# A change to a kernel

A Trainium2 kernel in Tile. Each change is traced through the code before it is run; then its result is given, and at the end why.

## The inputs

From the reference program:

~~~python
kernel_name = 'mk_gnn_ffn_d1_gnn_r8_d2da37'
~~~

The reference program's inputs, by name, type and shape:

~~~text
x: float32 [6250, 256]
src: int32 [200000]
dst: int32 [200000]
L0_gnn_W1: float32 [256, 256]
L0_gnn_b1: float32 [256]
L0_gnn_W2: float32 [256, 256]
L0_gnn_b2: float32 [256]
L0_gnn_W3: float32 [256, 256]
L0_gnn_b3: float32 [256]
L0_ffn_attention_mask: float32 [8, 1, 1, 512]
L0_ffn_wr: float32 [256, 1]
L0_ffn_br: float32 [1]
L0_ffn_w1: float32 [256, 1024]
L0_ffn_b1: float32 [1024]
L0_ffn_w2: float32 [1024, 256]
L0_ffn_b2: float32 [256]
~~~

## The kernel

This version passes the check below. Parts that the changes do not touch are left out, as marked.

~~~python
from contextlib import ExitStack
from math import ceil, sqrt
import concourse.bass as bass
import concourse.tile as tile
from concourse import mybir
from concourse.bass import ds
from concourse._compat import with_exitstack
FP = mybir.dt.float32
FR = mybir.dt.float32r
F16 = mybir.dt.float16
BF = mybir.dt.bfloat16
I32 = mybir.dt.int32
U16 = mybir.dt.uint16
AF = mybir.ActivationFunctionType
AX = mybir.AxisListType
OP = mybir.AluOpType
PSUM = bass.MemoryType.PSUM
DRAM = bass.MemoryType.DRAM
P = 128
# ... lines 20 to 25 left out
NT = (N + P - 1) // P
NP = NT * P
# ... lines 28 to 37 left out
RC = 200
RN = E // RC
K = 12
WMAX = 4
# ... lines 42 to 47 left out
BANK = 512
# ... lines 49 to 51 left out
def windows():
    banks = []
    for t in range(DENSE):
        n = P
        best = None
        for width in (4, 3, 2):
            made = []
            for d in range(0, n, width):
                w = min(width, n - d)
                a = t * P + d
                made.append((a, w, chunks_of(a, a + w)))
# ... lines 63 to 66 left out
        per = BANK // (NT * width)
        banks.append([made[i : i + per] for i in range(0, len(made), per)])
    return banks
BANKS = windows()
# ... lines 71 to 75 left out
SD = ceil(len(SLOTS) / P)
CHUNKS = [(t, k, n) for t in range(DENSE, NT) for n in [chunks_of(t * P, t * P + P)] for k in range(n)]
SC = SD + ceil(len(CHUNKS) / P)
SLOTS += [None] * (SD * P - len(SLOTS)) + [(t * P, P, k) for t, k, _ in CHUNKS]
SLOTS += [None] * (SC * P - len(SLOTS))
TILES = [[slot[0] // P for slot in SLOTS[c : c + P] if slot] for c in range(0, SC * P, P)]
SPAN = max(max(t) - min(t) for t in TILES) + 1
TILE0 = [min(min(t), NT - SPAN) for t in TILES]
WIDTHS = sorted({bank[0][1] for t in BANKS for bank in t}) + [P]
# ... lines 85 to 104 left out
):
    nc = tc.nc
    keep = ctx.enter_context(tc.tile_pool(name="keep", bufs=1))
    dram = ctx.enter_context(tc.tile_pool(name="c_dram", bufs=1, space=DRAM))
    work = ctx.enter_context(tc.tile_pool(name="c_work", bufs=2))
    small = ctx.enter_context(tc.tile_pool(name="c_small", bufs=4))
    ps_t = ctx.enter_context(tc.tile_pool(name="c_ps_t", bufs=2, space=PSUM))
    rows = dram.tile([NP, 2 * D + 1], FP, name="c_rows")
    counts = dram.tile([DENSE, P, NT * P], F16, name="counts")
# ... lines 114 to 118 left out
    b1p = build.enter_context(tc.tile_pool(name="b1p", bufs=1))
    codes = b1p.tile([P, 2, SD * P], F16, name="codes")
    hots = ExitStack()
    b2p = hots.enter_context(tc.tile_pool(name="b2p", bufs=2))
    f3p = hots.enter_context(tc.tile_pool(name="f3p", bufs=2))
    raws = ExitStack()
    raw = raws.enter_context(tc.tile_pool(name="raw", bufs=1)).tile([P, NT, D], FP, name="raw")
    at = b1p.tile([P, SC], I32, name="at")
    plan_sb = b1p.tile([P, 3 + SPAN, SC], FP, name="plan_sb")
    front = ExitStack()
    f1p = front.enter_context(tc.tile_pool(name="f1p", bufs=1, side="right"))
    f2p = front.enter_context(tc.tile_pool(name="f2p", bufs=2, side="right"))
    f4p = front.enter_context(tc.tile_pool(name="f4p", bufs=8, side="right"))
    ps_f = front.enter_context(tc.tile_pool(name="ps_f", bufs=2, space=PSUM))
    ps_x = front.enter_context(tc.tile_pool(name="ps_x", bufs=4, space=PSUM))
    ordered = {mybir.EngineType.PE, mybir.EngineType.Activation, mybir.EngineType.DVE, mybir.EngineType.Pool}
    guard = ExitStack()
    guard.enter_context(tc.manual_schedule(engines=ordered))
    XG = 7
    dst_rows = dst.rearrange("(r c) -> r c", c=RC)
    HP = 125
    HC = RN // HP
    head_i = f1p.tile([HP, HC], I32, name="head_i")
    with nc.allow_non_contiguous_dma(reason="the first of each row"):
        nc.sync.dma_start(head_i, dst_rows[:, 0:1].rearrange("(j p) one -> p (j one)", p=HP))
    def load_x(a):
        xt = f2p.tile([P, XG, D], FP, name="c_xt", bufs=3)
        full = XG if a + XG < NT else XG - 1
        nc.sync.dma_start(xt[:, :full, :], x[a * P : (a + full) * P, :].rearrange("(t p) d -> p t d", p=P))
        if full < XG:
            nc.vector.memset(xt[96:, full, :], 0.0)
            nc.sync.dma_start(xt[:LAST, full, :], x[(NT - 1) * P :, :])
        return xt
    xts = {a: load_x(a) for a in (0, XG)}
    diff_i = keep.tile([P, P], I32, name="c_diff_i")
    nc.gpsimd.iota(diff_i, pattern=[[1, P]], base=0, channel_multiplier=-1)
    up_i = keep.tile([P, P], I32, name="up_i")
    nc.gpsimd.iota(up_i, pattern=[[1, P]], base=0, channel_multiplier=0)
    node_i = keep.tile([P, NT], I32, name="c_node_i")
    nc.gpsimd.iota(node_i, pattern=[[P, NT]], base=0, channel_multiplier=1)
    up_w = b1p.tile([P, NT * WMAX, 2], F16, name="up_w")
    up_l = b1p.tile([P, P, 2], F16, name="up_l")
    nc.gpsimd.iota(up_w, pattern=[[1, NT * WMAX], [0, 2]], base=1, channel_multiplier=0, allow_small_or_imprecise_dtypes=True)
    nc.gpsimd.iota(up_l, pattern=[[1, P], [0, 2]], base=0, channel_multiplier=0, allow_small_or_imprecise_dtypes=True)
    ones = keep.tile([P, P], FP, name="ones")
    nc.vector.memset(ones, 1.0)
    for name, past in (("dst", NOWHERE), ("src", 0)):
        p_end = small.tile([P, 1], I32, name=f"past_{name}")
        nc.vector.memset(p_end, past)
        nc.sync.dma_start(ends[name][E:, :], p_end)
    for name, t_in in (("dst", dst), ("src", src)):
        nc.sync.dma_start(ends[name][:E, 0].rearrange("(a b) -> a b", a=16), t_in.rearrange("(a b) -> a b", a=16))
    ident = keep.tile([P, P], FP, name="c_ident")
    nc.vector.tensor_scalar(ident, diff_i, 0.0, None, op0=OP.is_equal)
    above = keep.tile([P, P], FP, name="c_above")
    nc.vector.tensor_scalar(above, diff_i, 0.0, None, op0=OP.is_gt)
    upto_here = f1p.tile([P, P], FP, name="upto_here")
    nc.vector.tensor_scalar(upto_here, diff_i, 0.0, None, op0=OP.is_ge)
    up_f = keep.tile([P, P], FP, name="up_f")
    nc.vector.tensor_copy(up_f, up_i)
    node_f = keep.tile([P, NT], FP, name="node_f")
    nc.vector.tensor_copy(node_f, node_i)
    after_f = f1p.tile([P, NT], FP, name="after_f")
    nc.vector.tensor_scalar(after_f, node_i, 1.0, None, op0=OP.add)
    up1 = f1p.tile([P, P], FP, name="up1")
    nc.vector.tensor_scalar(up1, diff_i, 1.0, None, op0=OP.is_equal)
    last = f1p.tile([P, P], FP, name="last")
    nc.vector.tensor_scalar(last, diff_i, float(1 - P), None, op0=OP.is_equal)
    ident_h = keep.tile([P, P], F16, name="c_ident_h")
    nc.vector.tensor_copy(ident_h, ident)
    ident_r = keep.tile([P, P], FR, name="c_ident_r")
    nc.vector.tensor_copy(ident_r, ident)
    up_h = keep.tile([P, P], F16, name="up_h")
    nc.vector.tensor_scalar(up_h, up_i, 1.0, None, op0=OP.add)
    digits = keep.tile([P, len(DIGITS), DMAX], I32, name="digits")
    for i, (shift, n) in enumerate(DIGITS):
        nc.vector.tensor_scalar(digits[:, i, :n], up_i[:, 1 : n + 1], shift, None, op0=OP.logical_shift_left)
    wg_sb = {}
    bg_sb = {}
    def load_w(i, pool, queue):
        wg_sb[i] = pool.tile([P, KD, D], FP, name=f"c_wg{i}", bufs=1)
        queue.dma_start(wg_sb[i], w_g[i].rearrange("(k p) f -> p k f", p=P))
    def load_b(i, pool, queue):
        bg_sb[i] = pool.tile([P, D], FP, name=f"c_bg{i}", bufs=1)
        queue.dma_start(bg_sb[i], b_g[i][None, :].to_broadcast([P, D]))
    load_w(0, f1p, nc.scalar)
# ... lines 205 to 211 stand in the diff
    key = keep.tile([P, NT], FP, name="key")
    nc.vector.memset(key, LOWEST)
    deg = keep.tile([P, NT], FP, name="c_deg")
    dinv = keep.tile([P, NT], FP, name="c_dinv")
    source = keep.tile([P, (SC - SD) * P], I32, name="source")
    local = keep.tile([P, (SC - SD) * P], F16, name="local")
    bad = keep.tile([P, 2 + len(WIDTHS)], FP, name="bad")
    nc.vector.memset(bad, 0.0)
    def rsqrt(r, v, n):
        nc.scalar.activation(r, v, AF.Sqrt)
        refine(r, v, n)
    def refine(r, v, n):
        nc.vector.reciprocal(r, r)
        e = small.tile([P, NT], FP, name="c_newton")[:, :n]
        nc.vector.tensor_mul(e, r, r)
        nc.vector.tensor_mul(e, e, v)
        nc.vector.tensor_scalar(e, e, -0.5, 1.5, op0=OP.mult, op1=OP.add)
        nc.vector.tensor_mul(r, r, e)
    def turn(z):
        pt = ps_t.tile([P, 2, D], FP, name="c_pt")
        for k in range(KD):
            nc.tensor.transpose(pt[:, 0, k * P : (k + 1) * P], z[:, k * P : (k + 1) * P], ident)
        return pt
    def columns(pt, func):
        zt = work.tile([P, KD, P], FP, name="c_zt")
        nc.scalar.activation(zt, pt[:, 0, :].rearrange("p (k d) -> p k d", k=KD), func)
        return zt
    def times(pt, zt, w_sb):
        for k in range(KD):
            nc.tensor.matmul(pt[:, 1, :], zt[:, k, :], w_sb[:, k, :], start=(k == 0), stop=(k == KD - 1))
        return pt[:, 1, :]
    halves_i = f1p.tile([HP, 2, HC], I32, name="halves_i")
    nc.vector.tensor_scalar(halves_i[:, 0, :], head_i, P - 1, None, op0=OP.bitwise_and)
    nc.vector.tensor_scalar(halves_i[:, 1, :], head_i, 7, None, op0=OP.logical_shift_right)
    halves_f = f1p.tile([HP, 2, HC], FP, name="halves_f")
    nc.vector.tensor_copy(halves_f, halves_i)
    hot_h = []
    for i, n in ((0, P), (1, NT)):
        made = f1p.tile([HP, HC, n], BF, name=f"hot_h{i}")
        nc.vector.tensor_tensor(
            made, up_f[:HP, None, :n].to_broadcast([HP, HC, n]), halves_f[:, i, :, None].to_broadcast([HP, HC, n]), op=OP.is_equal
        )
        hot_h.append(made)
    ps_h = ps_f.tile([P, NT], FP, name="ps_f")
    for j in range(HC):
        nc.tensor.matmul(ps_h, hot_h[0][:, j, :], hot_h[1][:, j, :], start=(j == 0), stop=(j == HC - 1))
    here = f1p.tile([P, NT], FP, name="heads_here")
    nc.vector.tensor_copy(here, ps_h)
    ps_l = ps_f.tile([P, 2, NT], FP, name="ps_f")
    nc.tensor.matmul(ps_l[:, 0, :], upto_here, here, start=True, stop=True)
    nc.tensor.matmul(ps_l[:, 1, :], ones, here, start=True, stop=True)
    of_tile = f1p.tile([P, NT], FP, name="of_tile")
    nc.vector.tensor_copy(of_tile, ps_l[:, 1, :])
    c1 = f1p.tile([P, NT], FP, name="c1")
    nc.vector.tensor_tensor_scan(c1, ones[:, :NT], of_tile, 0.0, op0=OP.mult, op1=OP.add)
    nc.vector.tensor_sub(c1, c1, of_tile)
    nc.vector.tensor_add(c1, c1, ps_l[:, 0, :])
    nc.vector.tensor_scalar(c1, c1, -1.0, 0.0, op0=OP.add, op1=OP.max)
    r_i = f1p.tile([P, NT], I32, name="r_i")
    nc.vector.tensor_copy(r_i, c1)
    c2 = f1p.tile([P, NT], FP, name="c2")
    def fetch_rows(a):
        found = []
        for c in range(a, a + XG):
            row = f4p.tile([P, RC], I32, name="row")
            nc.gpsimd.indirect_dma_start(
                out=row, out_offset=None, in_=dst_rows,
                in_offset=bass.IndirectOffsetOnAxis(ap=r_i[:, c : c + 1], axis=0),
            )
            found.append(row)
        return found
    def seek(c, row):
        junk = f2p.tile([P, RC], BF, name="junk_r")
        nc.vector.tensor_scalar(
            junk, row.bitcast(U16)[:, ::2], after_f[:, c : c + 1], None,
            op0=OP.is_lt, op1=OP.add, accum_out=c2[:, c : c + 1],
        )
    mvs = {}
    def spread_of(t):
        a, j = t // XG * XG, t % XG
        if j == 0:
            mvs[a] = small.tile([P, XG, 2], FP, name="c_mv7")
        st = small.tile([P, 6], FP, name="c_bn")
        nc.vector.bn_stats(st, xts[a][:, j, :])
        nc.vector.bn_aggr(mvs[a][:, j, :], st)
    def roots(a):
        var = small.tile([P, XG], FP, name="c_var7")
        nc.vector.tensor_scalar(var, mvs[a][:, :, 1], EPS, None, op0=OP.add)
        rstd = small.tile([P, XG], FP, name="c_rstd7")
        nc.scalar.activation(rstd, var, AF.Sqrt)
        return var, rstd
    def scales(a, var, rstd):
        refine(rstd, var, XG)
        off = small.tile([P, XG], FP, name="c_off7")
        nc.vector.scalar_tensor_tensor(off, mvs[a][:, :, 0], -1.0, rstd, op0=OP.mult, op1=OP.mult)
        return rstd, off
    def in_order(i):
        OC = 400
        SR = E // (4 * OC)
        here = f2p.tile([P, OC], I32, name="here")[:SR, :]
        then = f2p.tile([P, OC], I32, name="then")[:SR, :]
        a = i * SR * OC
        nc.sync.dma_start(here, dst[a : a + SR * OC].rearrange("(p c) -> p c", p=SR))
        nc.sync.dma_start(then, ends["dst"][a + 1 : a + SR * OC + 1, 0].rearrange("(p c) -> p c", p=SR))
        down = f2p.tile([P, OC], BF, name="down")[:SR, :]
        downs = small.tile([P, 1], FP, name="c_downs")[:SR, :]
        nc.vector.tensor_tensor(down, here, then, op=OP.is_gt)
        nc.vector.tensor_reduce(downs, down, axis=AX.X, op=OP.add)
        nc.vector.tensor_add(bad[:SR, 0:1], bad[:SR, 0:1], downs)
    flow = {}
    def normal(t, rstd, off):
        a, j = t // XG * XG, t % XG
        z = f2p.tile([P, D], FP, name="c_z", bufs=4)
        nc.scalar.activation(z, xts[a][:, j, :], AF.Identity, scale=rstd[:, j : j + 1], bias=off[:, j : j + 1])
        pt = ps_x.tile([P, 2, D], FP, name="ps_x")
        for k in range(KD):
            nc.tensor.transpose(pt[:, 0, k * P : (k + 1) * P], z[:, k * P : (k + 1) * P], ident)
        flow[t] = pt
    def product(t):
        if t >= 0:
            times(flow[t], columns(flow[t], AF.Copy), wg_sb[0])
    def stored(t):
        if t >= 0:
            nc.scalar.activation(raw[:, t, :], flow.pop(t)[:, 1, :], AF.Copy)
    for t in range(XG):
        spread_of(t)
    scaled = scales(0, *roots(0))
    for a in range(0, NT, XG):
        found = fetch_rows(a)
        if a + XG < NT:
            for t in range(a + XG, a + 2 * XG):
                spread_of(t)
            root = roots(a + XG)
        for t in range(a, a + XG):
            normal(t, *scaled)
            product(t - 1)
            stored(t - 2)
            seek(t, found[t - a])
            if t == a + 1 and a + 2 * XG < NT:
                xts[a + 2 * XG] = load_x(a + 2 * XG)
        if a + XG < NT:
            scaled = scales(a + XG, *root)
        if 0 < a <= 4 * XG:
            in_order(a // XG - 1)
# ... lines 356 to 396 stand in the diff
    hl = hl_pool.tile([P, NT, 2, D], FR, name="hl")
    lay = ExitStack()
    later = {}
    ps_a = lay.enter_context(tc.tile_pool(name="c_ps_a", bufs=2, space=PSUM))
    steps = []
    behind = []
    def at_start(n, work, *args):
        behind.append((len(steps) + n, 0, work, args))
    def at_end(n, work, *args):
        behind.append((len(steps) + n, 1, work, args))
    def run(end):
        due = [w for w in behind if w[0] <= len(steps) and w[1] == end]
        behind[:] = [w for w in behind if w not in due]
        for _, _, work, args in due:
            work(*args)
    def next_step():
        run(1)
        steps.append(None)
        run(0)
    def finish():
        while behind:
            next_step()
    def onward(layer, t, pa):
        xt = None
        if layer == 2:
            n = P if t < NT - 1 else LAST
            xt = later["2"].tile([P, D], FP, name="c_xt2", bufs=4)
            if n < P:
                nc.vector.memset(xt[96:, :], 0.0)
            nc.sync.dma_start(xt[:n, :], x[t * P : t * P + n, :])
        at_end(1, total, layer, t, pa, xt)
    def total(layer, t, pa, xt):
        z = later["l2"].tile([P, D], FP, name="c_z3", bufs=3)
        nc.vector.scalar_tensor_tensor(z, pa[:, :D], dinv[:, t : t + 1], bg_sb[layer], op0=OP.mult, op1=OP.add)
        nc.vector.scalar_tensor_tensor(z, pa[:, D:], dinv[:, t : t + 1], z, op0=OP.mult, op1=OP.add)
        if layer < 2:
            at_start(2, turned, layer, t, z)
        else:
            residual(t, z, xt)
    def turned(layer, t, z):
        at_end(0, positive, layer, t, turn(z))
    def positive(layer, t, pt):
        at_start(2, multiplied, layer, t, pt, columns(pt, AF.Relu))
    def multiplied(layer, t, pt, zt):
        at_end(0, sent_on, layer, t, times(pt, zt, wg_sb[layer + 1]))
    def sent_on(layer, t, pm):
        h = later["l2"].tile([P, D], FP, name="c_h")
        nc.scalar.activation(h, pm, AF.Copy, scale=dinv[:, t : t + 1])
        nc.scalar.dma_start(sent[layer + 1][t * P : (t + 1) * P, :], h)
    def residual(t, z, xt):
        nc.vector.tensor_add(z, z, xt)
        st = small.tile([P, 6], FP, name="c_bn")
        nc.vector.bn_stats(st, z)
        mv = small.tile([P, 2], FP, name="c_mv")
        nc.vector.bn_aggr(mv, st)
        var = small.tile([P, 1], FP, name="c_var")
        nc.vector.tensor_scalar(var, mv[:, 1:2], EPS, None, op0=OP.add)
        at_end(1, rooted, t, z, mv, var)
    def rooted(t, z, mv, var):
        rstd = small.tile([P, 1], FP, name="c_rstd")
        nc.scalar.activation(rstd, var, AF.Sqrt)
        at_end(1, normalised, t, z, mv, var, rstd)
    def normalised(t, z, mv, var, rstd):
        refine(rstd, var, 1)
        ys = later["2"].tile([P, 2 * D + 1], FP, name="ys")
        more = small.tile([P, 2], FP, name="c_more")
        nc.vector.tensor_scalar(more[:, 0:1], rstd, 1.0, None, op0=OP.add)
        nc.vector.scalar_tensor_tensor(more[:, 1:2], mv[:, 0:1], -1.0, rstd, op0=OP.mult, op1=OP.mult)
        nc.vector.tensor_scalar(ys[:, :D], z, mv[:, 0:1], rstd, op0=OP.subtract, op1=OP.mult)
        junk = later["2"].tile([P, D], FP, name="junk_w")
        weight = small.tile([P, 1], FP, name="c_weight")
        nc.vector.scalar_tensor_tensor(junk, ys[:, :D], 1.0, wr_sb, op0=OP.mult, op1=OP.mult, accum_out=weight)
        nc.vector.tensor_add(ys[:, 2 * D :], weight, br_sb)
        n = P if t < NT - 1 else LAST
# ... lines 471 to 481 left out
    def fetch(layer, b):
# ... lines 483 to 486 left out
        for j in range(min(GB, len(CHUNKS) - b * GB)):
            i = b * GB + j
            out_j = messages[b][:, j].rearrange("p two d -> p (two d)") if layer == 0 else messages[b][:, j, :]
            nc.gpsimd.indirect_dma_start(
                out=out_j, out_offset=None, in_=sent[layer],
                in_offset=bass.IndirectOffsetOnAxis(ap=source[:, i : i + 1], axis=0),
# ... lines 493 to 512 left out
    def add_set(layer, b):
        pick, half = halves.pop(b)
        for j in range(min(GB, len(CHUNKS) - b * GB)):
# ... lines 516 to 518 left out
            nc.tensor.matmul(
                open_sums[t], pick[:, j, :], half[:, j].rearrange("p two d -> p (two d)"), start=(k == 0), stop=False
            )
            if k == of - 1:
                nc.tensor.matmul(
                    open_sums[t], ident_r, hl[:, t].rearrange("p two d -> p (two d)"), start=False, stop=True
# ... lines 525 to 537 left out
    ps_b = hots.enter_context(tc.tile_pool(name="ps_b", bufs=2, space=PSUM))
    later["g"] = hots.enter_context(tc.tile_pool(name="ps_g1", bufs=2, space=PSUM))
    hot = {}
    def one_hot(s):
        n = min(K, SD * P - s)
        assert {s // P, (s + n - 1) // P} <= columns_made
        wide = NT * max(WIDTH[s : s + K])
        made = []
        for up, cols, code, name in ((up_w, wide, codes[:, 0, s : s + n], "hot_w"), (up_l, P, codes[:, 1, s : s + n], "hot_l")):
            rows_k = b2p.tile([P, K // 2, up.shape[1], 2], F16, name=name)
            nc.vector.tensor_tensor(
                rows_k[:, : n // 2, :cols, :],
                up[:, None, :cols, :].to_broadcast([P, n // 2, cols, 2]),
                code.rearrange("p (k two) -> p k two", two=2)[:, :, None, :].to_broadcast([P, n // 2, cols, 2]),
                op=OP.is_equal,
            )
            made.append(rows_k)
        return made
    def count_bank(strip, t, bank, s):
        pb = ps_b.tile([P, BANK], FP, name="ps_b")
        at_c = 0
        for node, width, chunks in bank:
            for c in range(chunks):
                k = s % K
                if k == 0:
                    hot[s] = hot.pop(s, None) or one_hot(s)
                if k == K // 4 and s - k + K < len(WIDTH):
                    hot[s - k + K] = one_hot(s - k + K)
# ... lines 566 to 572 left out
                if k == K - 1:
                    hot.pop(s - K)
# ... lines 575 to 577 left out
        while i < len(bank):
# ... lines 579 to 581 left out
            nc.scalar.activation(
                strip[:, :, d0 : d0 + n * width].rearrange("p h (a j) -> p h a j", j=width),
# ... lines 584 to 589 left out
    def counted(strip, t):
        if MOST[t] * P >= EXACT:
            top = small.tile([P, 1], FP, name="top")
            large = max(a - t * P + w for bank in BANKS[t] for a, w, n in bank if n * P >= EXACT)
            nc.vector.tensor_reduce(top, strip[:, :, :large], axis=AX.XY, op=OP.max)
            nc.vector.tensor_scalar(top, top, float(EXACT), None, op0=OP.is_ge)
            nc.vector.tensor_add(bad[:, 1:2], bad[:, 1:2], top)
        nc.vector.tensor_add(strip[:, t, :], strip[:, t, :], ident_h)
        nc.sync.dma_start(counts[t], strip.rearrange("p h d -> p (h d)"))
    def piece_of(layer, counts_7, i):
        piece = later["l3"].tile([P, PIECE, P], FR, name="piece")
        if layer is None or i not in CASTS[layer]:
# ... lines 602 to 605 left out
    def add_up(pa, piece, i, parts, sources=range(NT // PIECE)):
        for j in parts:
            q = i * PIECE + j
            nc.tensor.matmul(
                pa, piece[:, j, :], hl[:, q].rearrange("p two d -> p (two d)"),
# ... lines 611 to 618 left out
    def prepare(layer, now, n, order, cast):
        made = ready(layer, now, now["due"][n + 1]) if n >= LATE[layer > 0] - 5 else []
        if n + AHEAD < len(order):
            cast(n + AHEAD)
        for m in made:
            if m:
                rest(*m)
    def take(a):
        got = {}
        for name in ("dst", "src"):
            got[name] = f3p.tile([P, P], I32, name=f"got_{name}")
            nc.gpsimd.indirect_dma_start(
                out=got[name], out_offset=None, in_=ends[name],
                in_offset=bass.IndirectOffsetOnAxis(ap=at[:, a : a + 1], axis=0),
            )
        return got
    def codes_of(a, got):
        base, width = plan_sb[:, 0, a : a + 1], plan_sb[:, 2, a : a + 1]
        both = f3p.tile([P, 2, P], FP, name="both", bufs=1)
        j1 = f3p.tile([P, P], FP, name="j1", bufs=1)
        nc.vector.tensor_scalar(j1, got["dst"], base, None, op0=OP.subtract)
        if a >= SD:
            nc.vector.tensor_copy(both[:, 1, :], got["src"])
            nc.vector.scalar_tensor_tensor(both[:, 0, :], j1, width, j1, op0=OP.is_le, op1=OP.mult)
        else:
            code = f3p.tile([P, P], FP, name="code", bufs=1)
            hi_i = f3p.tile([P, P], I32, name="hi_i", bufs=1)
            nc.vector.tensor_scalar(hi_i, got["src"], 7, None, op0=OP.logical_shift_right)
            nc.vector.scalar_tensor_tensor(both[:, 1, :], hi_i, float(-P), got["src"], op0=OP.mult, op1=OP.add)
            nc.vector.scalar_tensor_tensor(code, hi_i, width, j1, op0=OP.mult, op1=OP.add)
            nc.vector.scalar_tensor_tensor(j1, j1, width, j1, op0=OP.is_le, op1=OP.mult)
            nc.vector.tensor_scalar(hi_i, j1, 0.0, None, op0=OP.is_gt)
            nc.vector.tensor_mul(both[:, 0, :], code, hi_i)
        return both
    def flipped(a, both, bank=None):
        pt = ps_t.tile([P, 2, D], FP, name="c_pt")[:, 0, :] if bank is None else bank
        pt = pt.rearrange("p (two q) -> p two q", two=2)
        for k in range(2):
            nc.tensor.transpose(pt[:, k, :], both[:, k, :], ident)
        if bank is None:
            at_end(0, column, a, pt)
        else:
            column(a, pt)
    columns_made = set()
    def column(a, pt):
        columns_made.add(a)
        if a < SD:
            nc.scalar.activation(codes[:, :, a * P : (a + 1) * P], pt, AF.Copy)
        else:
            g = slice((a - SD) * P, (a - SD + 1) * P)
            nc.scalar.activation(local[:, g], pt[:, 0, :], AF.Copy)
            nc.scalar.activation(source[:, g], pt[:, 1, :], AF.Copy)
    def send_x(i):
        for t in range(i * XG, (i + 1) * XG):
            nc.scalar.activation(hl[:, t, 0, :], raw[:, t, :], AF.Copy, scale=dinv[:, t : t + 1])
            nc.vector.scalar_tensor_tensor(
                hl[:, t, 1, :], raw[:, t, :], dinv[:, t : t + 1], hl[:, t, 0, :].bitcast(FP), op0=OP.mult, op1=OP.subtract
            )
        nc.sync.dma_start(
            sent[0][i * XG * P : (i + 1) * XG * P, :].bitcast(FP).rearrange("(t p) d -> p t d", p=P),
            hl[:, i * XG : (i + 1) * XG].rearrange("p t two d -> p t (two d)").bitcast(FP),
        )
    now = {"fetched": 0, "halved": 0, "added": 0}
    strips = {}
    pieces = {}
    s = 0
    order = [(t, i) for t in TILES_BY for i in range(NS)]
    place = {}
    for t, u in zip(TILES_BY, TILES_BY[1:]):
        m = len(BANKS[u])
        for i in range(NS - AHEAD):
            place[t, i] = BANKS[u][m * i // (NS - AHEAD) : m * (i + 1) // (NS - AHEAD)]
    now["due"] = pace(len(order) - 2 * NS, LATE[0]) + [SETS] * 2 * NS
    def cast(n):
# ... lines 693 to 700 stand in the diff
            flipped(a, both, ps_b.tile([P, BANK], FP, name="ps_b")[:, : 2 * P])
        flips.clear()
    def next_column():
        nonlocal last_take
        if taken:
            a, got = taken.pop(0)
            flips.append((a, codes_of(a, got)))
            if last_take < len(columns_by):
                taken.append((columns_by[last_take], take(columns_by[last_take])))
# ... lines 710 to 719 stand in the diff
        s = count_bank(strips[first_tile], first_tile, bank, s)
        if k % 4 == 1 and k // 4 + 2 < NT // XG:
            send_x(k // 4 + 2)
    counted(strips[first_tile], first_tile)
    for k in range(2 + (len(BANKS[first_tile]) + 2) // 4, NT // XG):
        send_x(k)
    raws.close()
    later["l2"] = lay.enter_context(tc.tile_pool(name="l2p", bufs=2, side="right"))
    later["l3"] = lay.enter_context(tc.tile_pool(name="l3p", bufs=3, side="right"))
    firsts = ExitStack()
    later["2"] = firsts.enter_context(tc.tile_pool(name="firsts", bufs=2, side="right"))
    by_turn = [f3p, later["2"]]
    load_b(0, later["2"], nc.sync)
    load_w(1, later["2"], nc.sync)
    for n in range(AHEAD):
        cast(n)
    for n, (t, i) in enumerate(order):
        prepare(0, now, n, order, cast)
        flip()
        if taken and (taken[0][0] >= SD or (taken[0][0] - 2) * P <= s):
            next_column()
        if i == 0:
            pa = new_sums()
            u = TILES_BY[n // NS + 1] if n + NS < len(order) else None
            if u is not None:
                strips[u] = by_turn[(n // NS + 1) % 2].tile([P, NT, P], F16, name="strip", bufs=1)
        banks = place.get((t, i), [])
        m = max(1, len(banks))
        for k in range(m):
            if banks:
                s = count_bank(strips[u], u, banks[k], s)
            add_up(pa, pieces[n], i, range(PIECE * k // m, PIECE * (k + 1) // m))
        gathered(0, now, now["due"][n])
        if banks and i == NS - AHEAD - 1:
            counted(strips[u], u)
        pieces.pop(n)
        if i == NS - 1:
            onward(0, t, pa)
            strips.pop(t)
        next_step()
    finish()
    guard.close()
    firsts.close()
    hots.close()
    later["2"] = lay.enter_context(tc.tile_pool(name="later2", bufs=2))
    later["g"] = lay.enter_context(tc.tile_pool(name="ps_g2", bufs=2, space=PSUM))
    l8p = lay.enter_context(tc.tile_pool(name="l8p", bufs=8))
    w2p = lay.enter_context(tc.tile_pool(name="w2p", bufs=1))
    load_b(1, w2p, nc.sync)
    load_w(2, w2p, nc.sync)
    load_b(2, w2p, nc.sync)
    wr_sb = w2p.tile([P, D], FP, name="c_wr")
    nc.sync.dma_start(wr_sb, wr.rearrange("d o -> o d").to_broadcast([P, D]))
    def load(t, i):
        whole = l8p.tile([P, PIECE, P], F16, name="whole")
        nc.sync.dma_start(
            whole.rearrange("p h d -> p (h d)"), counts[t][:, i * PIECE * P : (i + 1) * PIECE * P]
        )
        return whole
    with tc.manual_schedule(engines=ordered):
        for layer in (1, 2):
            now = {"fetched": 0, "halved": 0, "added": 0}
            pieces = {}
            sources = SOURCES[layer - 1]
            order = [(t, i) for i in sources for t in range(2)]
            order += [(t, i) for t in range(2, DENSE) for i in range(NS)]
            now["due"] = pace(len(order), LATE[1])
            def arrive(i):
                for q in range(i * PIECE, (i + 1) * PIECE):
                    m = l8p.tile([P, D], FP, name="message")
                    nc.sync.dma_start(m, sent[layer][q * P : (q + 1) * P, :])
                    nc.scalar.activation(hl[:, q, 0, :], m, AF.Copy)
                    nc.vector.tensor_sub(hl[:, q, 1, :], m, hl[:, q, 0, :].bitcast(FP))
# ... lines 793 to 815 left out
    ps_o = ctx.enter_context(tc.tile_pool(name="c_ps_o", bufs=3, space=PSUM))
# ... lines 817 to 829 left out
    with nc.allow_non_contiguous_dma(reason="a small bias, by partition"):
# ... lines 831 to 833 left out
    def totals(part, n):
        ps = ps_o.tile([P, n], FP, name="c_po")
        nc.tensor.matmul(ps, ones, part, start=True, stop=True)
        return ps
    bits = ffn.tile([P, 1], I32, name="bits")
    over = small.tile([P, NT], FP, name="c_over")
    mine = small.tile([P, 1], FP, name="c_mine")
    nc.vector.tensor_scalar(over, key, 0.0, None, op0=OP.is_ge, op1=OP.add, accum_out=mine)
    minus = small.tile([P, 1], I32, name="c_minus")
# ... lines 843 to 845 left out
    for i, (shift, n) in enumerate(DIGITS):
        tried = small.tile([P, DMAX], I32, name="c_tried")[:, :n]
# ... lines 848 to 855 left out
        some = small.tile([P, DMAX], FP, name="c_some")[:, :n]
        nc.vector.tensor_reduce(some, reach, axis=AX.X, op=OP.add)
        enough = small.tile([P, DMAX], FP, name="c_enough")[:, :n]
        digit = small.tile([P, 1], FP, name="c_digit")
        nc.vector.tensor_scalar(enough, totals(some, n), float(TOP), None, op0=OP.is_ge, op1=OP.add, accum_out=digit)
        digit_i = small.tile([P, 1], I32, name="c_digit_i")
# ... lines 862 to 865 left out
    def places(marks, name):
        pl = ps_o.tile([P, NT], FP, name="c_po")
        nc.tensor.matmul(pl, above, marks, start=True, stop=True)
        sums = small.tile([P, NT], FP, name="c_sums")
        nc.vector.tensor_copy(sums, totals(marks, NT))
        upto = small.tile([P, NT], FP, name="c_upto")
        nc.vector.tensor_tensor_scan(upto, ones[:, :NT], sums, 0.0, op0=OP.mult, op1=OP.add)
        place = ffn.tile([P, NT], FP, name=name)
        nc.vector.tensor_sub(place, upto, sums)
# ... lines 875 to 879 left out
    more = small.tile([P, 1], FP, name="c_more")
    nc.vector.tensor_scalar(kept, key, least, None, op0=OP.is_gt, op1=OP.add, accum_out=more)
    left = small.tile([P, 1], FP, name="c_left")
    nc.vector.tensor_scalar(left, totals(more, 1), -1.0, float(TOP), op0=OP.mult, op1=OP.add)
    first = places(equal, "eq_place")
    nc.vector.tensor_scalar(first, first, left, None, op0=OP.is_lt)
    nc.vector.tensor_mul(first, first, equal)
    nc.vector.tensor_add(kept, kept, first)
    place = places(kept, "place")
    far = small.tile([P, NT], FP, name="c_far")
    nc.vector.tensor_scalar(far, kept, -FAR, FAR, op0=OP.mult, op1=OP.add)
# ... lines 891 to 902 left out
    nc.vector.tensor_tensor(node2[:, 0], hot, tile_of, op=OP.mult)
    nc.vector.tensor_scalar(node2[:, 1], hot, node_f[:, 0:1], None, op0=OP.mult)
    ps_p = ps_o.tile([P, 2, TC], FP, name="c_po")
    for a in range(0, NT, PIECE):
        row = ffn4.tile([P, PIECE, P // 2, 2], BF, name="pick_row", bufs=2)
        nc.vector.tensor_tensor(
            row,
            up_b.rearrange("p (c two) -> p c two", two=2)[:, None, :, :].to_broadcast([P, PIECE, P // 2, 2]),
# ... lines 911 to 913 left out
        for j in range(PIECE):
            t = a + j
            nc.tensor.matmul(
                ps_p, row[:, j].rearrange("p c two -> p (c two)"), node2[:, :, :, t], start=(t == 0), stop=(t == NT - 1)
# ... lines 918 to 920 left out
    nc.vector.scalar_tensor_tensor(picked, ps_p[:, 0, :], float(P), picked, op0=OP.mult, op1=OP.add)
    past = ffn.tile([P, TC], FP, name="past")
    nc.vector.tensor_scalar(past, node_f[:, :TC], float(TOP), float(N), op0=OP.is_ge, op1=OP.mult)
# ... lines 924 to 930 left out
    for g, n in enumerate(groups):
# ... lines 932 to 934 left out
        for j in range(n):
            ysg = ffn4.tile([P, 2 * D + 1], FP, name="ysg", bufs=8)
            nc.gpsimd.indirect_dma_start(
# ... lines 938 to 940 left out
                in_offset=bass.IndirectOffsetOnAxis(ap=pick[:, a + j : a + j + 1], axis=0),
            )
            got.append(ysg)
# ... lines 944 to 956 left out
        for j in range(n):
# ... lines 958 to 964 left out
            nc.vector.scalar_tensor_tensor(
                o, o, got[j][:, 2 * D :], got[j][:, D : 2 * D], op0=OP.mult, op1=OP.add
            )
            s = nc.gpsimd.indirect_dma_start(
                out=out,
                out_offset=bass.IndirectOffsetOnAxis(ap=pick[:, a + j : a + j + 1], axis=0),
# ... lines 971 to 978 left out
    nc.vector.tensor_reduce(against, bad, axis=AX.X, op=OP.add)
    nc.vector.tensor_scalar(flag, totals(against, 1)[:1, :], 0.0, None, op0=OP.is_gt)
# ... lines 981 to 1004 left out
):
    nc = tc.nc
    consts = ctx.enter_context(tc.tile_pool(name="consts", bufs=1))
# ... lines 1008 to 1010 left out
    small = ctx.enter_context(tc.tile_pool(name="small", bufs=4))
# ... lines 1012 to 1015 left out
    slots = dram.tile([NSLOT, 2], I32, name="slots")
# ... lines 1017 to 1035 left out
    above = consts.tile([P, P], FP, name="above")
    nc.vector.tensor_scalar(above, diff_i, 0.0, None, op0=OP.is_gt)
    upto = consts.tile([P, P], FP, name="upto")
    nc.vector.tensor_scalar(upto, diff_i, 0.0, None, op0=OP.is_ge)
    before = consts.tile([P, P], FP, name="before")
    nc.vector.tensor_scalar(before, diff_i, 0.0, None, op0=OP.is_lt)
# ... lines 1042 to 1047 left out
    sp = sort.enter_context(tc.tile_pool(name="sort", bufs=1))
# ... lines 1049 to 1060 left out
    for i in range(3):
        w_sb = consts.tile([P, KD, D], FP, name=f"wg{i}")
        nc.sync.dma_start(w_sb, w_g[i].rearrange("(k p) f -> p k f", p=P))
        wg_sb.append(w_sb)
        b_sb = consts.tile([P, D], FP, name=f"bg{i}")
        nc.sync.dma_start(b_sb, b_g[i][None, :].to_broadcast([P, D]))
        bg_sb.append(b_sb)
# ... lines 1068 to 1081 left out
    nc.sync.dma_start(slots.rearrange("(p k) two -> p (k two)", p=P), fill.rearrange("p k two -> p (k two)"))
    mine = sp.tile([P, NT], FP, name="mine")
    for t in range(NT):
        m = sp2.tile([P, EC], BF, name="mask")
        nc.vector.tensor_scalar(m, t_b, float(t), None, op0=OP.is_equal, op1=OP.add, accum_out=mine[:, t : t + 1])
    ps_pre = ps_m.tile([P, NT], FP, name="ps_m")
    nc.tensor.matmul(ps_pre, above, mine, start=True, stop=True)
# ... lines 1089 to 1098 left out
    nc.vector.tensor_tensor_scan(gend, ones[:, :NT], ng, 0.0, op0=OP.mult, op1=OP.add)
    first = sp.tile([P, NT], FP, name="first")
    nc.vector.tensor_sub(first, gend, ng)
    nc.vector.scalar_tensor_tensor(first, first, float(GE), pre, op0=OP.mult, op1=OP.add)
    nc.vector.tensor_scalar(first, first, -1.0, None, op0=OP.add)
# ... lines 1104 to 1111 left out
    nc.tensor.matmul(ps_end[:NT, :], upto[:NT, :NT], col[:NT, :], start=True, stop=True)
# ... lines 1113 to 1124 left out
    for t in range(NT):
# ... lines 1126 to 1128 left out
        nc.vector.tensor_tensor_scan(run, ones_e, m, first[:, t : t + 1], op0=OP.mult, op1=OP.add)
# ... lines 1130 to 1133 left out
    nc.vector.scalar_tensor_tensor(dst_i, dst_i, float(NCH), t_i, op0=OP.mult, op1=OP.add)
    for c in range(EC):
        s = nc.gpsimd.indirect_dma_start(
            out=slots,
            out_offset=bass.IndirectOffsetOnAxis(ap=dst_i[:, c : c + 1], axis=0),
# ... lines 1139 to 1143 left out
        tc.declare_no_dep(s.ins, group="slots", reason="each edge has a row of its own")
# ... lines 1145 to 1165 left out
    def rsqrt(r, v, n):
        nc.scalar.activation(r, v, AF.Sqrt)
        nc.vector.reciprocal(r, r)
        e = small.tile([P, NT], FP, name="newton")[:, :n]
        nc.vector.tensor_mul(e, r, r)
        nc.vector.tensor_mul(e, e, v)
        nc.vector.tensor_scalar(e, e, -0.5, 1.5, op0=OP.mult, op1=OP.add)
        nc.vector.tensor_mul(r, r, e)
    deg = consts.tile([P, NT], FP, name="deg")
    nc.vector.tensor_scalar(deg, ps_deg, 1.0, None, op0=OP.add)
    dinv = consts.tile([P, NT], FP, name="dinv")
    rsqrt(dinv, deg, NT)
    def stats(mv, rstd):
        for t in range(NT):
            st = small.tile([P, 6], FP, name="bn")
            nc.vector.bn_stats(st, h[:, t, :])
            nc.vector.bn_aggr(mv[:, t, :], st)
        var = small.tile([P, NT], FP, name="var")
# ... lines 1184 to 1192 left out
    slot = gp.tile([P, NCH, 2], I32, name="slot")
    nc.sync.dma_start(slot.rearrange("p k two -> p (k two)"), slots.rearrange("(p k) two -> p (k two)", p=P))
# ... lines 1195 to 1203 left out
    for layer in range(3):
        for t in range(NT):
            z = work.tile([P, D], FP, name="z")
            if layer == 0:
                nc.vector.tensor_scalar(
                    z, h[:, t, :], mv1[:, t, 0:1], rstd1[:, t : t + 1], op0=OP.subtract, op1=OP.mult
                )
            else:
                nc.vector.scalar_tensor_tensor(
                    z, h[:, t, :], dinv[:, t : t + 1], bg_sb[layer - 1], op0=OP.mult, op1=OP.add
# ... lines 1214 to 1221 left out
        with tc.manual_schedule(engines={mybir.EngineType.DVE}):
            sums = {}
            for g in range(NG + LAG):
                if g < NG:
                    msg = gp8.tile([P, GC, D], FP, name="msg")
                    for j in range(GC):
                        nc.gpsimd.indirect_dma_start(
# ... lines 1229 to 1231 left out
                            in_offset=bass.IndirectOffsetOnAxis(ap=slot[:, g * GC + j, 0:1], axis=0),
# ... lines 1233 to 1252 left out
    rk2 = ranks.enter_context(tc.tile_pool(name="ranks2", bufs=2))
# ... lines 1254 to 1258 left out
    with nc.allow_non_contiguous_dma(reason="a small bias, by partition"):
# ... lines 1260 to 1266 left out
    for t in range(NT):
# ... lines 1268 to 1272 left out
        nc.vector.scalar_tensor_tensor(
            h[:, t, :], h[:, t, :], dinv[:, t : t + 1], bg_sb[2], op0=OP.mult, op1=OP.add
# ... lines 1275 to 1280 left out
    for t in range(NT):
        n = P if t < NT - 1 else LAST
        ys = ffn4.tile([P, 2, D], FP, name="ys")
        nc.vector.tensor_scalar(
            ys[:, 0, :], h[:, t, :], mv2[:, t, 0:1], rstd2[:, t : t + 1], op0=OP.subtract, op1=OP.mult
        )
        junk = rk2.tile([P, D], FP, name="junk")
        nc.vector.scalar_tensor_tensor(
            junk, ys[:, 0, :], 1.0, wr_sb, op0=OP.mult, op1=OP.mult, accum_out=weight[:, t : t + 1]
# ... lines 1290 to 1299 left out
    line = rk.tile([P, NT, P], FP, name="line")
# ... lines 1301 to 1309 left out
    for t in range(NT):
        at = key[:, t : t + 1]
        over = rk2.tile([P, NP], BF, name="over")
        if t:
            nc.vector.tensor_scalar(
                over[:, : t * P], line2[:, : t * P], at, None,
                op0=OP.is_ge, op1=OP.add, accum_out=higher[:, 0, t : t + 1],
            )
        nc.vector.tensor_scalar(
            over[:, t * P :], line2[:, t * P :], at, None,
            op0=OP.is_gt, op1=OP.add, accum_out=higher[:, 1, t : t + 1],
        )
        same = rk2.tile([P, P], FP, name="same")
        nc.vector.scalar_tensor_tensor(
            same, line[:, t, :], at, before, op0=OP.is_equal, op1=OP.mult, accum_out=higher[:, 2, t : t + 1]
# ... lines 1325 to 1329 left out
    nc.vector.tensor_scalar(late, rank, float(TOP), FAR, op0=OP.is_ge, op1=OP.mult)
# ... lines 1331 to 1336 left out
    nc.vector.scalar_tensor_tensor(where, where, float(TC), rank_i, op0=OP.mult, op1=OP.add)
# ... lines 1338 to 1343 left out
    nc.sync.dma_start(picks.rearrange("(p k) two -> p (k two)", p=P), none.rearrange("p k two -> p (k two)"))
    for t in range(NT):
        s = nc.gpsimd.indirect_dma_start(
            out=picks,
            out_offset=bass.IndirectOffsetOnAxis(ap=where[:, t : t + 1], axis=0),
# ... lines 1349 to 1353 left out
        tc.declare_no_dep(s.ins, group="picks", reason="each rank has a row of its own")
        tc.add_to_no_dep_group("picks", s.ins)
    pick = ffn.tile([P, TC, 2], I32, name="pick")
    nc.sync.dma_start(pick.rearrange("p k two -> p (k two)"), picks.rearrange("(p k) two -> p (k two)", p=P))
    ranks.close()
    ffn2 = ctx.enter_context(tc.tile_pool(name="ffn2", bufs=2))
    for a in range(0, TC, 4):
# ... lines 1361 to 1363 left out
        for j in range(n):
            ysg = ffn4.tile([P, 2, D], FP, name="ysg", bufs=8)
            nc.gpsimd.indirect_dma_start(
# ... lines 1367 to 1369 left out
                in_offset=bass.IndirectOffsetOnAxis(ap=pick[:, a + j, 0:1], axis=0),
            )
            got.append(ysg)
# ... lines 1373 to 1385 left out
        for j in range(n):
# ... lines 1387 to 1393 left out
            nc.vector.scalar_tensor_tensor(
                o, o, pick[:, a + j, 1:2].bitcast(FP), got[j][:, 1, :], op0=OP.mult, op1=OP.add
            )
            s = nc.gpsimd.indirect_dma_start(
                out=out,
                out_offset=bass.IndirectOffsetOnAxis(ap=pick[:, a + j, 0:1], axis=0),
# ... lines 1400 to 1408 left out
def kernel(**inputs):
# ... lines 1410 to 1414 left out
    plan = np.zeros((3 + SPAN, SC * P), np.float32)
    plan[1, :] = E
    rows_of = np.full(SC * P, P, np.float16)
    for s, slot in enumerate(SLOTS):
# ... lines 1419 to 1423 left out
    plan = plan.reshape(3 + SPAN, SC, P).transpose(2, 0, 1)
    fits = np.full((P, len(WIDTHS), P + NT), 2.0 * E, np.float32)
    fits[:, :, :P] = 0
    for t in range(NT):
        made = [w for bank in BANKS[t] for w in bank] if t < DENSE else [(t * P, P, chunks_of(t * P, t * P + P))]
        i = WIDTHS.index(made[0][1])
        for a, w, n in made:
            fits[a % P // WIDTHS[i], i, P + t] = n * P
    for i, w in enumerate(WIDTHS):
# ... lines 1433 to 1441 left out
    with tile.TileContext(nc) as tc:
        edges = (aps["x"], aps["src"], aps["dst"])
        rest = (g[:3], g[3:], *(aps[n] for n in _F), out)
        with tc.tile_pool(name="flags", bufs=1) as pool:
# ... lines 1446 to 1452 left out
~~~

## The check

Each version is built for the chip and then run in the instruction-level simulator with its race detector on. The run must end, and the outputs must be finite and agree with the reference within bounds. A version can fail by a data race, a semaphore race, a deadlock, NaN or inf, wrong values, a read of memory that it has not written, or a refusal by the build. The simulator fills memory that was never written with NaN and refuses most reads of bytes that still belong to an earlier tile. Tile gives a tile its slot at its first write; tiles of one tag take their slots in the order in which the code first writes them, while other ready work may be reordered; a deadlock over slots is found when the kernel is built.

## Change 1, to the kernel above

~~~diff
--- before.py
+++ after.py
@@ -205,7 +205,13 @@
     row_sb = f1p.tile([P, SC * P], F16, name="row_sb")
     nc.scalar.dma_start(row_sb, rows_of[None, :].to_broadcast([P, SC * P]))
     nc.scalar.dma_start(plan_sb, plan)
-    fits_sb = f1p.tile([P, len(WIDTHS), P + NT], FP, name="fits_sb")
+    lent = b2p.tile([P, K // 2, NT * WMAX, 2], F16, name="hot_w").rearrange("p k w two -> p (k w two)").bitcast(FP)
+    lent_to = 0
+    def lend(n):
+        nonlocal lent_to
+        lent_to += n
+        return lent[:, lent_to - n : lent_to]
+    fits_sb = lend(len(WIDTHS) * (P + NT)).rearrange("p (w n) -> p w n", n=P + NT)
     nc.scalar.dma_start(fits_sb, fits)
     br_sb = keep.tile([P, 1], FP, name="c_br")
     nc.scalar.dma_start(br_sb, br[None, :].to_broadcast([P, 1]))
@@ -356,41 +362,44 @@
     product(NT - 1)
     stored(NT - 2)
     stored(NT - 1)
-    spread = f1p.tile([P, SC * P], FP, name="spread")
+    lent_too = f3p.tile([P, NT, P], F16, name="strip", bufs=1).rearrange("p h d -> p (h d)").bitcast(FP)
+    spread = lent_too[:, : SC * P]
+    own_all, overs = lent_too[:, SC * P : SC * P + SC * SPAN], lent_too[:, SC * P + SC * SPAN :]
     nc.vector.tensor_scalar(spread, row_sb, node_f[:, 0:1], None, op0=OP.is_equal)
-    upto = f1p.tile([P, NT + 1], FP, name="upto")
+    upto = lend(NT + 1)
     nc.vector.memset(upto[:, 0:1], 0.0)
     nc.vector.scalar_tensor_tensor(upto[:, 1:], c1, float(RC), c2, op0=OP.mult, op1=OP.add)
     ps_d = ps_f.tile([P, NT], FP, name="ps_f")
     nc.tensor.matmul(ps_d, up1, upto[:, 1:], start=True, stop=False)
     nc.tensor.matmul(ps_d, last, upto[:, :NT], start=False, stop=True)
-    first = f1p.tile([P, NT], FP, name="first")
+    first = lend(NT)
     nc.vector.tensor_copy(first, ps_d)
-    begin = f1p.tile([P, SC], FP, name="begin")
-    def begins(a, b):
+    begin = lend(SC)
+    def begins(a, b, ps):
+        ps = ps.rearrange("p (c s) -> p c s", s=SPAN)
         for c in range(a, b):
             t0 = TILE0[c]
-            ps_s = ps_f.tile([P, SPAN], FP, name="ps_f")
-            nc.tensor.matmul(ps_s, spread[:, c * P : (c + 1) * P], first[:, t0 : t0 + SPAN], start=True, stop=True)
-            junk = small.tile([P, SPAN], FP, name="junk_s")
-            nc.vector.scalar_tensor_tensor(
-                junk, ps_s, 1.0, plan_sb[:, 3:, c], op0=OP.mult, op1=OP.mult, accum_out=begin[:, c : c + 1]
-            )
+            nc.tensor.matmul(
+                ps[:, c - a, :], spread[:, c * P : (c + 1) * P], first[:, t0 : t0 + SPAN], start=True, stop=True
+            )
+        own = own_all[:, a * SPAN : b * SPAN].rearrange("p (c s) -> p c s", s=SPAN)
+        nc.vector.tensor_mul(own, ps, plan_sb[:, 3:, a:b].rearrange("p s c -> p c s"))
+        nc.vector.tensor_reduce(begin[:, a:b], own, axis=AX.X, op=OP.add)
         nc.vector.tensor_add(begin[:, a:b], begin[:, a:b], plan_sb[:, 1, a:b])
         nc.vector.tensor_scalar(begin[:, a:b], begin[:, a:b], float(E), None, op0=OP.min)
         nc.vector.tensor_copy(at[:, a:b], begin[:, a:b])
-    begins(0, 1)
+    def fitting(ps):
+        ps = ps.rearrange("p (w n) -> p w n", n=NT)
+        for i in range(len(WIDTHS)):
+            nc.tensor.matmul(ps[:, i, :], fits_sb[:, i, :P], deg, start=True, stop=True)
+        over = overs[:, : len(WIDTHS) * NT].rearrange("p (w n) -> p w n", n=NT)
+        nc.vector.tensor_tensor(over, ps, fits_sb[:, :, P:], op=OP.is_gt)
+        nc.vector.tensor_reduce(bad[:, 2:], over, axis=AX.X, op=OP.add)
+    begins(0, 1, ps_f.tile([P, SPAN], FP, name="ps_f"))
     nc.vector.tensor_sub(deg, upto[:, 1:], first)
-    whole_deg = f1p.tile([P, NT], FP, name="whole_deg")
+    whole_deg = lend(NT)
     nc.vector.tensor_scalar(whole_deg, deg, 1.0, 1.0, op0=OP.add, op1=OP.max)
     rsqrt(dinv, whole_deg, NT)
-    begins(1, SC)
-    for i in range(len(WIDTHS)):
-        ps_w = ps_f.tile([P, NT], FP, name="ps_f")
-        nc.tensor.matmul(ps_w, fits_sb[:, i, :P], deg, start=True, stop=True)
-        over = small.tile([P, NT], FP, name="c_over")
-        nc.vector.tensor_tensor(over, ps_w, fits_sb[:, i, P:], op=OP.is_gt)
-        nc.vector.tensor_reduce(bad[:, 2 + i : 3 + i], over, axis=AX.X, op=OP.add)
     front.close()
     gnn = ExitStack()
     hl_pool = gnn.enter_context(tc.tile_pool(name="gnn1", bufs=1, side="right"))
@@ -693,8 +702,8 @@
         t, i = order[n]
         pieces[n] = piece_of(0 if n < len(order) - 2 * NS else None, strips[t][:, i * PIECE : (i + 1) * PIECE, :], i)
     columns_by = [0] + list(range(SD, SC)) + list(range(1, SD))
-    taken = [(columns_by[0], take(columns_by[0])), (columns_by[1], take(columns_by[1]))]
-    last_take = 2
+    taken = [(columns_by[0], take(columns_by[0]))]
+    last_take = 1
     flips = []
     def flip():
         for a, both in flips:
@@ -710,10 +719,14 @@
                 last_take += 1
     first_tile = TILES_BY[0]
     send_x(0)
+    begins(1, SC, ps_b.tile([P, BANK], FP, name="ps_b")[:, : (SC - 1) * SPAN])
     next_column()
     flip()
     next_step()
+    taken.append((columns_by[2], take(columns_by[2])))
+    last_take = 3
     send_x(1)
+    fitting(ps_b.tile([P, BANK], FP, name="ps_b")[:, : len(WIDTHS) * NT])
     strips[first_tile] = f3p.tile([P, NT, P], F16, name="strip", bufs=1)
     next_column()
     for k, bank in enumerate(BANKS[first_tile]):
~~~

### Trace

1. The diff, in order.
 - Hunk 1: `fits_sb` leaves `f1p`. It becomes the first part of `lent`, an fp32 view of one `hot_w` tile in `b2p` (2 slots). `lend(n)` hands out further columns.
 - Hunk 2, views: `lent_too` is an fp32 view of one `strip` tile in `f3p` (1 slot), cut into `spread`, `own_all` and `overs`. `upto`, `first`, `begin` and `whole_deg` come from `lend`.
 - Hunk 2, work: `begins` takes a PSUM operand, fills one bank for all its columns, then multiplies and reduces. `fitting` does the same for the widths. Only `begins(0, 1, ...)` stays before `front.close()`.
 - Hunk 3: one `take` before the loop instead of two, with `last_take = 1`.
 - Hunk 4: `begins(1, SC, ...)` and `fitting(...)` run on `ps_b` tiles. The third take is appended by hand and `last_take = 3`.

2. Does `lend` stay inside the borrowed tile? The tile has K//2 * NT * WMAX * 2 = 6*NT*8 = 48*NT halves, so 24*NT floats. NT is defined from N, whose line is left out, but the code bounds it. `XG = 7` steps cover exactly NT, so NT is a multiple of 7. `in_order` runs for four values of a, up to 28, so NT is at least 35. WIDTHS holds at most 2, 3, 4 and P, so W is at most 4. The requests are W*(128+NT) + (NT+1) + NT + SC + NT. At NT = 35 and W = 4 that is 652 + 36 + 35 + SC + 35 = 758 + SC, against 840. At NT = 49 it is 708 + 50 + 49 + SC + 49 = 856 + SC, against 1176. SC up to 82 fits the tighter case. The five ranges are disjoint because `lent_to` only grows.

3. Does `lent_too` hold its three parts? It has NT*128 halves, so 64*NT floats. It needs SC*P + SC*SPAN + W*NT. At NT = 49 that means SC*(128+SPAN) + 196 <= 3136, so SC = 16 with SPAN = 20 needs 2564. Likewise `ps_b` needs (SC-1)*SPAN <= 512, and W*NT <= 512 holds for NT up to 128. The first line that fixes SLOTS, on which SPAN rests, is left out, so these two sums cannot be formed. An excess would be refused in the build. This stays as residual risk, with no printed line showing an excess.

4. Is the view legal? `.rearrange(...)` merges contiguous dims and `.bitcast(FP)` pairs halves. 48*NT and 128*NT are even, and tile starts are padded, so fp32 starts fall on 4 bytes. `fits_sb` is viewed `[P, W, P+NT]`, the shape `fits` is built with. Nothing to object to.

5. Who writes each borrowed range before its first read?
 - `fits_sb`: the scalar DMA.
 - `spread`: `tensor_scalar(spread, row_sb, ...)`, before any `begins`.
 - `upto`: the memset of column 0 and the `scalar_tensor_tensor` into `1:`.
 - `first`: the copy from `ps_d`.
 - `own`: `tensor_mul` writes `a*SPAN : b*SPAN` before its reduce.
 - `over`: `tensor_tensor` writes it before its reduce.
 - `begin[:, a:b]`: the reduce writes it, where formerly each `accum_out` did.
 
 All closed; `whole_deg` is likewise written by its `tensor_scalar` before `rsqrt` reads it.

6. `begins` by hand. Trip (0, 1): `ps` is `[P, SPAN]`, viewed `[P, 1, SPAN]`; one matmul writes index 0. Trip (1, SC): c = 1 writes index 0, c = 8 writes index 7, and c = SC-1 writes index SC-2, the last of SC-1 rows. Each matmul is `start=True, stop=True` into one bank. Could a later start damage an earlier result? The Trainium skill's PSUM page says `first_mm` clears the written-bits of the bank and not its data. No second matmul accumulates onto those columns, so each result stands. `fitting` writes index i = 0 to W-1 in the same way. `tensor_mul` has one PSUM input, `ps`; `plan_sb[:, 3:, a:b]` is in SBUF with its free dims swapped, giving `[P, b-a, SPAN]`. That respects the one-PSUM-input limit of VectorE. The reduces write `[P, b-a]` and `[P, W]`; `bad` has 2+W columns, so `bad[:, 2:]` matches. All are fp32.

7. Is `at` ready for each take? `take(columns_by[0])` reads column 0, written by `begins(0, 1, ...)`. Column SD is read by `take(columns_by[1])`, now issued inside the first `next_column`. That call stands after `begins(1, SC, ...)`, whose `tensor_copy(at[:, a:b], ...)` writes it. The old early take would have read it unwritten, and hunk 3 removes that take. Tile adds the wait from the tracked write.

8. Does the take bookkeeping agree? The first `next_column` pops 0; `last_take` 1 is below the length, so index 1 is appended and `last_take` becomes 2. Then index 2 is appended by hand and `last_take` is 3. The list is [1, 2], as in the old code after its first call. The second `next_column` pops 1 and appends index 3. The `got_*` slots (2): take 0 in slot 0, take 1 in slot 1. Take 2 needs slot 0, whose reader `codes_of(0, got)` precedes it. Take 3 needs slot 1 after `codes_of` of index 1. No cycle.

9. Can the borrowed slots deadlock? `hot_w`: `lent` holds one slot. `one_hot(0)` takes the other, and `one_hot(12)` at k = 3 wants the slot of `lent`. The last users of `lent` are `begins(1, SC)` and `fitting`, both written before the first `count_bank`, so every ordered engine reaches them first. `strip` has one slot; the next strip is first written by the activation in `count_bank`, after the last reduce over `over`. The tile is created after `fitting`, and no access to the old views follows. No cycle here either.

10. PSUM pools: `ps_f` and `ps_x` belong to `front` and are closed, so the moved calls use `ps_b`, entered earlier under `hots`. Open banks are `ps_t` 2, `c_ps_a` 2, `ps_b` 2 and `ps_g1` 2, eight in all. The `ps_b` order is begins, flip of column 0, fitting (wants the begins slot, free after `tensor_mul`), then the bank tiles. On the ordered DVE the `tensor_mul` precedes `codes_of(0)`. On PE the begins matmuls precede the transposes. Every reuse waits on earlier work only.

11. Does anything survive `front.close()` that it should not? The moved calls read or write `spread`, `first`, `begin`, `fits_sb`, `deg`, `plan_sb` and `at`. These live in `f3p`, `b2p`, `keep` and `b1p`. `row_sb`, `c1` and `c2` in `f1p` have their last reads before the close. `send_x(0)` needs `dinv`, written by `rsqrt` before the close. Released space in `front` only shrinks the footprint.

12. Python names: `lent_to` is a function local declared before `lend`, so `nonlocal` binds. `c_over` still has its later use in `small`, and `junk_s` has no remaining printed use. The moved `fitting` fills `bad[:, 2:]` long before `against` sums `bad`.

13. Forecast: no fault is met on the printed lines. The riskiest new access is the second `hot_w` tile over `lent`; it closes because `fitting(...)` is written ahead of every `count_bank`. What remains open is capacity, SC*(P+SPAN) in the strip and (SC-1)*SPAN in one bank, which would be a build refusal if exceeded. A pass is expected.

Verdict before the run: it passes the check (chance of passing: 82 in 100).

### Result

The version passed the check. It also gave the right result on a Trainium2 chip.

## Why change 1 passed

A near version deadlocked:

~~~text
DeadlockException: Deadlock detected!
Tile got_dst_1838 (needed by I-1841, InstDMACopy from kernel.py::639) is waiting for a slot of tag 'got_dst' (without tag= or offset=, a tile's tag is its name) of pool 'f3p' (bufs=2); all of that tag's slots are held by got_dst_1735, got_dst_1787.
Tile pick_sel_2101 (needed by I-2102, InstTensorTensor from kernel.py::507) is waiting for a slot of tag 'pick_sel' (without tag= or offset=, a tile's tag is its name) of pool 'l3p' (bufs=2); all of that tag's slots are held by pick_sel_2069, pick_sel_2080.
If the tiles on a line above must be live at the same time, raise bufs= for their tag or give some of them another tag.
[cut]
~~~

From that version to this one:

~~~diff
--- before.py
+++ after.py
@@ -724,5 +724,5 @@
     flip()
     next_step()
-    taken += [(a, take(a)) for a in columns_by[1:3]]
+    taken.append((columns_by[2], take(columns_by[2])))
     last_take = 3
     send_x(1)
~~~

The change could most easily have broken in its third and fourth hunks, where the takes are booked. `take` allocates one `got_dst` and one `got_src` tile per call from `f3p`, which has `bufs=2`. A slot comes free only after `codes_of` has read its tile.

With `last_take = 1`, the first `next_column()` pops column 0, runs `codes_of` on it and itself takes `columns_by[1]`. One unread pair is then live. `taken.append((columns_by[2], take(columns_by[2])))` adds the second, so two slots hold two live tiles. The next `next_column()` reads the older one before it takes again.

The near version's `taken += [(a, take(a)) for a in columns_by[1:3]]` takes `columns_by[1]` a second time and then `columns_by[2]`. Three unread pairs need three slots, and each tag has two. The third take is written before the `next_column()` that would read the first. Each later `next_column()` reads one pair and takes one, so the list stays at three. The message shows such a wait: `got_dst_1838` waits while `got_dst_1735` and `got_dst_1787` hold every slot. The three names are 52 and 51 apart, while the appended takes of `columns_by[1]` and `columns_by[2]` stand back to back, so these are likely takes of later `next_column()` calls. The `pick_sel` line is likely the other half of the cycle. Its pool `l3p` is opened only after the first strip is counted, and both `take` and `fetch` issue `nc.gpsimd.indirect_dma_start` on an engine in `ordered`. The gathers that would let a `pick_sel` slot go then stand behind the stuck take, and the `codes_of` that would free a `got_dst` slot stands behind the `pick_sel` work on the Vector engine.

The rule comes from the code (`bufs=2`, and the order of takes and reads) and from the message: tiles of one tag live at once must not outnumber its slots.

The trace in hindsight. The forecast was right. Step 8 decided it: it counted the list as [1, 2] after the appended take and gave each take a slot whose reader comes earlier. That is the point on which the near version failed. Step 13 named the borrowed `hot_w` tile as the riskiest access; the near run shows the take count was at least as fragile.



Steps 2 and 3 rested on left-out lines from which `NT`, `SC` and `SPAN` are computed. The pass settles the open capacity doubt of step 3: the build accepted the strip and bank views. The right result on the chip was also reported for this version.

To carry over. When a change moves prefetches around a helper that itself prefetches, list the tiles of that tag live after each call, including the helper's own take, and compare the count with `bufs` before the next reader.
